# A change to a kernel

A Trainium2 kernel in Tile for eight cores. Each change is traced through the code before it is run; then its result is given, and at the end why.

## The reference

~~~python
import numpy as np
import jax
import jax.numpy as jnp
def _softmax(x, axis=-1):
    return jax.nn.softmax(x, axis=axis)
def _gelu(x):
    return jax.nn.gelu(x, approximate=True)
def _silu(x):
    return jax.nn.silu(x)
def _sigmoid(x):
    return jax.nn.sigmoid(x)
def _layernorm(x, axis=-1, eps=1e-05):
    m = jnp.mean(x, axis=axis, keepdims=True)
    v = jnp.var(x, axis=axis, keepdims=True)
    return (x - m) / jnp.sqrt(v + eps)
def _scatter_add(tgt, idx, src, axis=0):
    return tgt.at[idx].add(src)
def _segment_sum(src, seg, n):
    return jax.ops.segment_sum(src, seg, n)
kernel_name = 'mk_adj_preln_d1_adj_r2_e95156'
def setup_float32(seed: int=0):
    np.random.seed(seed)
    _w = jnp.asarray
    def _rec_inputs():
        import jax
        import jax.numpy as jnp
        _gk = jax.random.key(0)
        x = -0.0005207 + 1.001 * jax.random.normal(jax.random.fold_in(_gk, 1), (4096, 128), jnp.float32)
        _w = (1.0 + jnp.arange(4096, dtype=jnp.float32)) ** (-0.5)
        _w = _w / _w.mean()
        _pij = jnp.clip(0.000488281 * _w[:, None] * _w[None, :], 0.0, 1.0)
        _a = jax.random.uniform(jax.random.fold_in(_gk, 2), (4096, 4096)) < _pij
        _a = jnp.logical_or(_a, jnp.eye(4096, dtype=bool))
        _af = _a.astype(jnp.float32)
        _af = _af * jax.random.uniform(jax.random.fold_in(_gk, 3), (4096, 4096), jnp.float32, 0.05, 1)
        adj = _af
        return (x, adj)
    x, adj = _rec_inputs()
    def _L0_gnn_setup():
        import jax, jax.numpy as jnp
        import numpy as np
        N = 4096
        D = 128
        L = 3
        def _cxin_conv(x, a, eps, W, b):
            ax = a @ x
            h = ax + (1.0 + eps[0]) * ax
            for i in range(L):
                h = jax.nn.relu(h @ W[i].T + b[i])
            return h
        key = jax.random.key(0)
        ks = jax.random.split(key, 8)
        s = 1.0 / np.sqrt(D)
        return {'x1': jax.random.normal(ks[0], (N, D), jnp.float32), 'x2': jax.random.normal(ks[1], (N, D), jnp.float32), 'G1': jax.random.uniform(ks[2], (N, N), jnp.float32), 'G2': jax.random.uniform(ks[3], (N, N), jnp.float32), 'eps1': jnp.zeros((1,), jnp.float32), 'eps2': jnp.zeros((1,), jnp.float32), 'W1': jax.random.normal(ks[4], (L, D, D), jnp.float32) * s, 'b1': jnp.zeros((L, D), jnp.float32), 'W2': jax.random.normal(ks[5], (L, D, D), jnp.float32) * s, 'b2': jnp.zeros((L, D), jnp.float32), 'Wm': jax.random.normal(ks[6], (D, 2 * D), jnp.float32) * (1.0 / np.sqrt(2 * D)), 'bm': jnp.zeros((D,), jnp.float32)}
    _L0_gnn_all = _L0_gnn_setup()
    _L0_gnn_in = {k: v for k, v in _L0_gnn_all.items() if k in ('x2', 'eps1', 'eps2', 'W1', 'b1', 'W2', 'b2', 'Wm', 'bm')}
    del _L0_gnn_all
    return {'x': x, 'adj': adj, 'L0_gnn_x2': _L0_gnn_in['x2'], 'L0_gnn_eps1': _L0_gnn_in['eps1'], 'L0_gnn_eps2': _L0_gnn_in['eps2'], 'L0_gnn_W1': _L0_gnn_in['W1'], 'L0_gnn_b1': _L0_gnn_in['b1'], 'L0_gnn_W2': _L0_gnn_in['W2'], 'L0_gnn_b2': _L0_gnn_in['b2'], 'L0_gnn_Wm': _L0_gnn_in['Wm'], 'L0_gnn_bm': _L0_gnn_in['bm']}
def reference_float32(x, adj, L0_gnn_x2, L0_gnn_eps1, L0_gnn_eps2, L0_gnn_W1, L0_gnn_b1, L0_gnn_W2, L0_gnn_b2, L0_gnn_Wm, L0_gnn_bm):
    import jax
    import jax.numpy as jnp
    def _L0_gnn_ref(x1, x2, G1, G2, eps1, eps2, W1, b1, W2, b2, Wm, bm):
        import jax, jax.numpy as jnp
        import numpy as np
        N = 4096
        D = 128
        L = 3
        def _cxin_conv(x, a, eps, W, b):
            ax = a @ x
            h = ax + (1.0 + eps[0]) * ax
            for i in range(L):
                h = jax.nn.relu(h @ W[i].T + b[i])
            return h
        out1 = _cxin_conv(x1, G1, eps1, W1, b1)
        out2 = _cxin_conv(x2, G2, eps2, W2, b2)
        merged = jnp.concatenate((out1, out2), axis=1)
        return merged @ Wm.T + bm
    h = jnp.maximum(_layernorm(x, axis=-1), 0.0)
    x = x + _L0_gnn_ref(h, L0_gnn_x2, adj, adj, L0_gnn_eps1, L0_gnn_eps2, L0_gnn_W1, L0_gnn_b1, L0_gnn_W2, L0_gnn_b2, L0_gnn_Wm, L0_gnn_bm)
    return x
_drawn_inputs = setup_float32
def setup_float32(seed=0):
    import zlib
    import numpy as np
    out = dict(_drawn_inputs(seed))
    spreads = {'L0_gnn_b1': (0.0, 0.1), 'L0_gnn_b2': (0.0, 0.1), 'L0_gnn_bm': (0.0, 0.1)}
    factors = {}
    for name, (base, spread) in spreads.items():
        noise = np.random.default_rng([zlib.crc32(name.encode()), seed]).standard_normal(out[name].shape)
        drawn = base * np.exp(spread * noise) if base else spread * noise
        out[name] = jnp.asarray(drawn.astype(out[name].dtype))
    for name, factor in factors.items():
        out[name] = (out[name] * factor).astype(out[name].dtype)
    return out
def setup_inputs():
    return {k: jnp.asarray(v).astype(jnp.bfloat16) for k, v in setup_float32(0).items()}
def reference(**inputs):
    out = reference_float32(**{k: v.astype(jnp.float32) for k, v in inputs.items()})
    return jax.tree.map(lambda v: v.astype(jnp.bfloat16), out)
~~~

## The kernel

This version passes the check below.

~~~python
from contextlib import ExitStack
import concourse.bass as bass
from concourse import mybir
from concourse.libnrt import get_dma_mask_from_physical
from concourse.replica_groups import logical_to_physical_core_id
from concourse.masks import make_identity
BF = mybir.dt.bfloat16
F32 = mybir.dt.float32
ALU = mybir.AluOpType
ACTF = mybir.ActivationFunctionType
ENG = mybir.EngineType
KT = 16
R = 512
H = 2048
WARM = 6
CHUNKS = [(0, 2, 128), (256, 2, 128)]
def input_shard_spec():
    return {
        "adj": (None, "hbm"),
        "x": ("hbm", None),
        "L0_gnn_x2": ("hbm", None),
    }
def kernel(tc, ins, outs):
    nc = tc.nc
    x, adj, x2 = ins["x"], ins["adj"], ins["L0_gnn_x2"]
    W = [ins["L0_gnn_W1"], ins["L0_gnn_W2"]]
    B = [ins["L0_gnn_b1"], ins["L0_gnn_b2"]]
    EPS = [ins["L0_gnn_eps1"], ins["L0_gnn_eps2"]]
    Wm, bm = ins["L0_gnn_Wm"], ins["L0_gnn_bm"]
    out = outs[0]
    n_ = [t_ * p_ for _, t_, p_ in CHUNKS]
    with ExitStack() as es:
        sb = es.enter_context(tc.tile_pool(name="sb", bufs=1))
        ps = es.enter_context(tc.tile_pool(name="ps", bufs=1, space=bass.MemoryType.PSUM))
        es.enter_context(tc.manual_schedule())
        def st(shape, dt, name):
            return sb.tile(shape, dt, name=name, tag=name)
        def pt(shape, dt, name, tag, bufs):
            return ps.tile(shape, dt, name=name, tag=tag, bufs=bufs)
        xg = [st([128, 4, 128], BF, f"xg{g}") for g in range(4)]
        x2t = [st([128, 1, 1024], BF, f"x2t{h}") for h in range(2)]
        def rows(t, k0, n):
            return t[k0 * 128:(k0 + n) * 128, :].rearrange("(k p) d -> p k d", p=128)
        wr = [st([128, 3, 128], BF, f"wr{b}") for b in range(2)]
        wmr = st([128, 256], BF, "wmr")
        sm = st([6, 128], BF, "sm")
        bmr = st([1, 128], BF, "bmr")
        epsb = st([128, 2], BF, "epsb")
        xres = [st([p_, t_, 128], BF, f"xres{ch}") for ch, (_, t_, p_) in enumerate(CHUNKS)]
        nc.sync.dma_start(out=xg[0][:], in_=rows(x, 0, 4))
        w0r = st([128, 128], BF, "w0r")
        nc.scalar.dma_start(out=w0r[:], in_=W[1][0])
        nc.scalar.preload_act_table(ACTF.Sqrt)
        ident = st([128, 128], BF, "ident")
        make_identity(nc, ident[:])
        for b in (1, 0):
            nc.gpsimd.dma_start(out=epsb[:, b:b + 1], in_=EPS[b][:].partition_broadcast(128))
        def xload(g, i):
            nc.gpsimd.dma_start(out=xg[g][:, 2 * i:2 * i + 2], in_=rows(x, 4 * g + 2 * i, 2))
        xload(1, 0)
        gpid = nc.gpsimd.partition_id()
        for b in range(2):
            nc.gpsimd.dma_start(out=sm[3 * b:3 * b + 3, :], in_=B[b][:, :])
        nc.gpsimd.remote_dma_hostgen_rebase()
        order = [("t", 0), (0, 0, 2), (0, 2, 2), (1, 0, 4), (0, 4, 4), (1, 4, 4), ("t", 1), (0, 8, 4), (0, 12, 4),
                 (1, 8, 4), (1, 12, 4)]
        at = {pc_: st([128, pc_[2], R], BF, f"at{pc_[0]}_{pc_[1]}") for pc_ in order if len(pc_) == 3}
        for arm in tc.SwitchCoreId([ENG.SP], n=256):
            rank = arm.logical % 8
            g, p = rank // 2, rank % 2
            for pc_ in order:
                if pc_[0] == "t":
                    nc.sync.dma_start_transpose(out=x2t[pc_[1]][:], in_=x2[pc_[1] * 1024:(pc_[1] + 1) * 1024, :])
                else:
                    s, k0, nk = pc_
                    off = H * (p if s else 1 - p) + R * g
                    nc.sync.dma_start_transpose(out=at[pc_][:], in_=adj[off:off + R, k0 * 128:(k0 + nk) * 128])
        pace = st([1, 8], BF, "pace")
        def after(i, pc_):
            nc.gpsimd.tensor_copy(out=pace[0:1, i:i + 1], in_=at[pc_][0:1, 0, 0:1])
        def wload(b):
            nc.gpsimd.dma_start(out=wr[b][:], in_=W[b][:, :, :].rearrange("l o i -> (l o) i").rearrange(
                "(p r) i -> p r i", r=3))
        after(0, (0, 0, 2))
        xload(1, 1)
        after(1, (0, 2, 2))
        xload(2, 0)
        after(2, (1, 0, 4))
        xload(2, 1)
        after(3, (0, 4, 4))
        xload(3, 0)
        after(4, (1, 4, 4))
        xload(3, 1)
        nc.gpsimd.tensor_copy(out=pace[0:1, 5:6], in_=x2t[1][0:1, 0, 0:1])
        wload(0)
        after(6, (0, 8, 4))
        wload(1)
        after(7, (0, 12, 4))
        nc.gpsimd.dma_start(out=wmr[:], in_=Wm[:, :])
        nc.gpsimd.dma_start(out=bmr[:], in_=bm[:].rearrange("(o d) -> o d", o=1))
        for ch, (r0, t_, p_) in enumerate(CHUNKS):
            nc.gpsimd.dma_start(out=xres[ch][:], in_=x[bass.ds((gpid // 2) * R + r0, t_ * p_), :].rearrange(
                "(p t) d -> p t d", t=t_))
        def atk(s, k):
            for (s_, k0, nk), t in at.items():
                if s_ == s and k0 <= k < k0 + nk:
                    return t[:, k - k0, :]
        junk = st([128, 512], BF, "junk")
        nc.vector.memset(junk[:], 0.0)
        ones = st([1, 128], BF, "ones")
        nc.vector.memset(ones[:], 1.0)
        lneps = st([128, 1], F32, "lneps")
        nc.vector.memset(lneps[:], 1e-5)
        wp = pt([128, 512], F32, "warm", "mlp", 2)
        for _ in range(WARM):
            nc.tensor.matmul(wp[:], lhsT=junk[:, 0:128], rhs=junk[:], start=True, stop=True)
        hg = [st([128, 4, 128], BF, f"hg{g}") for g in range(4)]
        rs_, mv_ = {}, {}
        def stats(g):
            xv = xg[g]
            stt = st([128, 4, 6], F32, f"stt{g}")
            mv = st([128, 4, 2], F32, f"mv{g}")
            rs = st([128, 4], F32, f"rs{g}")
            for k in range(4):
                nc.vector.bn_stats(out=stt[:, k, :], in_=xv[:, k, :])
            for k in range(4):
                nc.vector.bn_aggr(out=mv[:, k, :], in_=stt[:, k, :])
            nc.scalar.activation(out=rs[:], in_=mv[:, :, 1], func=ACTF.Sqrt, bias=lneps[:])
            rs_[g], mv_[g] = rs, mv
        def norm(g):
            xv, rs, mv = xg[g], rs_[g], mv_[g]
            nc.vector.reciprocal(rs[:], rs[:])
            nb = st([128, 4], F32, f"nb{g}")
            nc.vector.scalar_tensor_tensor(out=nb[:], in0=mv[:, :, 0], scalar=-1.0, in1=rs[:], op0=ALU.mult, op1=ALU.mult)
            for k in range(2):
                nc.vector.tensor_scalar(hg[g][:, k, :], xv[:, k, :], rs[:, k:k + 1], nb[:, k:k + 1],
                                        op0=ALU.mult, op1=ALU.add)
            nc.vector.tensor_scalar(hg[g][:, 0:2, :], hg[g][:, 0:2, :], 0.0, None, op0=ALU.max)
            for k in range(2, 4):
                nc.scalar.activation(out=hg[g][:, k, :], in_=xv[:, k, :], func=ACTF.Relu,
                                     bias=nb[:, k:k + 1], scale=rs[:, k:k + 1])
        x2s = [st([128, 4, 128], BF, f"x2s{g}") for g in range(4)]
        esc = st([128, 2], F32, "esc")
        w0t = st([128, 128], BF, "w0t")
        def start():
            p = pt([128, 128], BF, "pw0", "mlp", 2)
            nc.tensor.transpose(p[:], w0r[:], ident[:])
            nc.scalar.activation(out=w0t[:], in_=p[:], func=ACTF.Copy)
            nc.scalar.activation(out=esc[:], in_=epsb[:], func=ACTF.Copy, bias=2.0)
        def flip(g):
            p = pt([128, 4, 128], F32, f"px{g}", "mlp", 2)
            for k in range(4):
                j = (4 * (g % 2) + k) * 128
                nc.tensor.matmul(p[:, k, :], lhsT=x2t[g // 2][:, 0, j:j + 128], rhs=w0t[:], start=True, stop=True)
            nc.scalar.activation(out=x2s[g][:], in_=p[:], func=ACTF.Copy, scale=esc[:, 1:2])
        stat = [[hg[k // 4][:, k % 4, :] for k in range(KT)], [x2s[k // 4][:, k % 4, :] for k in range(KT)]]
        acc = {}
        def main(s, b, ks, chunks=None):
            chunks = [(0, R)] if s == 0 else [(r0, n_[i]) for i, (r0, _, _) in enumerate(CHUNKS) if chunks in (None, i)]
            for r0, n in chunks:
                if (s, r0, b) not in acc:
                    acc[s, r0, b] = pt([128, n], F32, f"acc{s}{r0}{b}", f"acc{s}{r0}{b}", 1)
            for k in ks:
                for r0, n in chunks:
                    nc.tensor.matmul(acc[s, r0, b][:], lhsT=stat[b][k], rhs=atk(s, k)[:, r0:r0 + n],
                                     start=(k == 0), stop=(k == KT - 1))
        wt = st([128, 2, 3, 128], BF, "wt")
        wmt = st([128, 2, 128], BF, "wmt")
        bias = st([128, 6], F32, "bias")
        def weights(b):
            p = pt([128, 6, 128], BF, f"pw{b}", "mlp", 2)
            for r in range(3):
                nc.tensor.transpose(p[:, r, :], wr[b][:, r, :], ident[:])
            if b:
                for h in range(2):
                    nc.tensor.transpose(p[:, 3 + h, :], wmr[:, h * 128:(h + 1) * 128], ident[:])
                nc.tensor.transpose(p[:, 5, 0:6], sm[:, :], ident[0:6, 0:6])
            nc.vector.tensor_copy(out=wt[:, b].rearrange("q l o -> q (l o)").rearrange("q (p r) -> q r p", r=3), in_=p[:, 0:3, :])
            if b:
                nc.vector.tensor_copy(out=wmt[:], in_=p[:, 3:5, :])
                nc.vector.tensor_copy(out=bias[:], in_=p[:, 5, 0:6])
            else:
                nc.vector.tensor_scalar(wt[:, b, 0, :], wt[:, b, 0, :], esc[:, b:b + 1], None, op0=ALU.mult)
        part = [st([128, 2, 256], BF, f"part{h}") for h in range(2)]
        own = [st([128, n], BF, f"own{ch}") for ch, n in enumerate(n_)]
        def send_out(b):
            for h in range(2):
                dst, src = part[h][:, b, :], acc[0, 0, b][:, h * 256:(h + 1) * 256]
                if b == 0:
                    nc.scalar.activation(out=dst, in_=src, func=ACTF.Copy)
                else:
                    nc.vector.tensor_copy(out=dst, in_=src)
        start()
        stats(0)
        flip(0)
        norm(0)
        main(0, 1, range(0, 2))
        main(0, 0, range(0, 2))
        flip(1)
        main(0, 1, range(2, 4))
        main(0, 0, range(2, 4))
        main(1, 1, range(0, 4))
        main(1, 0, range(0, 4))
        stats(1)
        norm(1)
        main(0, 1, range(4, 8))
        main(0, 0, range(4, 8))
        stats(2)
        norm(2)
        main(1, 1, range(4, 8))
        main(1, 0, range(4, 8))
        flip(2)
        flip(3)
        main(0, 0, range(8, 12))
        main(0, 1, range(8, 12))
        stats(3)
        norm(3)
        for b in (1, 0):
            main(0, b, range(12, 16))
            send_out(b)
        weights(0)
        main(1, 1, range(8, 12))
        main(1, 0, range(8, 12))
        weights(1)
        recv = [st([128, 2, 256], BF, f"recv{h}") for h in range(2)]
        gat = [st([p_, 8, t_, 128], BF, f"gat{ch}") for ch, (_, t_, p_) in enumerate(CHUNKS)]
        osb = [st([p_, t_, 128], BF, f"osb{ch}") for ch, (_, t_, p_) in enumerate(CHUNKS)]
        with tc.collective(replica_groups=[list(range(8))],
                           shared_outs=[t[:] for t in (*recv, *gat)], sems=2 + len(CHUNKS)) as cc:
            for arm in tc.SwitchCoreId([ENG.Pool], n=256):
                base, rank, node = arm.logical - arm.logical % 8, arm.logical % 8, arm.node_id_4
                p0 = logical_to_physical_core_id(base + (rank ^ 1), node)
                for ch in range(2):
                    cc.remote_dma(recv[ch][:], part[ch][:], remote_sem=cc.sems[ch], pid=p0 % 8,
                                  routing_id=arm.pa.rid,
                                  dma_engine_mask=get_dma_mask_from_physical(int(arm) % 128, p0))
            for ch in range(2):
                cc.wait_inc(cc.sems[ch], 16, acquire=[recv[ch][:]])
            def evac(b, t, src, bi):
                if b == 0:
                    nc.scalar.activation(out=t, in_=src, func=ACTF.Relu, bias=bi)
                else:
                    nc.vector.tensor_scalar(t, src, bi, 0.0, op0=ALU.add, op1=ALU.max)
            cur = {}
            def own_out(ch):
                nc.scalar.activation(out=own[ch][:], in_=acc[1, CHUNKS[ch][0], 0][:], func=ACTF.Copy)
            def tile(ch, l, b):
                return pt([128, n_[ch]], F32, f"pm{ch}{l}{b}", f"acc00{b}" if ch else "mlp", 1 if ch else 2)
            def recv_in(ch):
                nc.tensor.matmul(acc[1, CHUNKS[ch][0], 1][:], lhsT=ident[:], rhs=recv[ch][:, 1, :], start=False, stop=False)
                pm = tile(ch, 0, 0)
                nc.tensor.matmul(pm[:], lhsT=wt[:, 0, 0, :], rhs=recv[ch][:, 0, :], start=True, stop=False)
                nc.tensor.matmul(pm[:], lhsT=wt[:, 0, 0, :], rhs=own[ch][:], start=False, stop=True)
                h_out(ch, 0, 0, pm)
            def h_out(ch, l, b, pm):
                t = st([128, n_[ch]], BF, f"h{ch}{l}{b}")
                evac(b, t[:], pm[:], bias[:, 3 * b + l:3 * b + l + 1])
                cur[ch, b] = t[:]
            def first(ch):
                h_out(ch, 0, 1, acc[1, CHUNKS[ch][0], 1])
            def layer(ch, l):
                for b in (1, 0):
                    pm = tile(ch, l, b)
                    nc.tensor.matmul(pm[:], lhsT=wt[:, b, l, :], rhs=cur[ch, b], start=True, stop=True)
                    h_out(ch, l, b, pm)
            pf = {}
            def residual(ch):
                for t in range(CHUNKS[ch][1]):
                    p = pt([128, 128], F32, f"pf{ch}{t}", f"acc1{CHUNKS[ch][0]}{t}", 1)
                    nc.tensor.matmul(p[:], lhsT=ident[:], rhs=xres[ch][:, t, :], start=True, stop=False)
                    nc.tensor.matmul(p[:], lhsT=ones[:], rhs=bmr[:], start=False, stop=False)
                    pf[ch, t] = p
            def final(ch):
                t_ = CHUNKS[ch][1]
                for t in range(t_):
                    for b in (1, 0):
                        lt = cur[ch, b].rearrange("q (p t) -> q t p", t=t_)[:, t, :]
                        nc.tensor.matmul(pf[ch, t][:], lhsT=lt, rhs=wmt[:, b, :], start=False, stop=(b == 0))
                for t in range(t_):
                    if ch == 0 or t:
                        nc.scalar.activation(out=osb[ch][:, t, :], in_=pf[ch, t][:], func=ACTF.Copy)
                    else:
                        nc.vector.tensor_copy(out=osb[ch][:, t, :], in_=pf[ch, t][:])
            main(1, 0, range(12, KT), 0)
            own_out(0)
            main(1, 1, range(12, 15), 0)
            main(1, 0, range(12, KT), 1)
            own_out(1)
            recv_in(0)
            main(1, 1, range(15, KT), 0)
            first(0)
            main(1, 1, range(12, 14), 1)
            layer(0, 1)
            recv_in(1)
            main(1, 1, range(14, KT), 1)
            first(1)
            residual(0)
            layer(0, 2)
            layer(1, 1)
            final(0)
            residual(1)
            layer(1, 2)
            final(1)
            for arm in tc.SwitchCoreId([ENG.Pool, ENG.SP], n=256):
                base, rank, node = arm.logical - arm.logical % 8, arm.logical % 8, arm.node_id_4
                p0 = logical_to_physical_core_id(base, node)
                if rank == 0:
                    me = int(arm) % 128
                    tot = sum(bin(get_dma_mask_from_physical(
                        logical_to_physical_core_id(base + k, node), me)).count("1") for k in range(1, 8))
                    def blocks(ch):
                        r0, t_, p_ = CHUNKS[ch]
                        return out[:, :].rearrange("(k r) d -> k r d", k=8)[:, r0:r0 + t_ * p_, :].rearrange(
                            "k (p t) d -> p k (t d)", t=t_)
                    for ch in range(2):
                        nc.sync.dma_start(out=blocks(ch)[:, 0], in_=osb[ch][:].rearrange("p t d -> p (t d)"))
                    for ch in range(2):
                        cc.wait_inc(cc.sems[2 + ch], tot, acquire=[gat[ch][:]])
                        nc.sync.dma_start(out=blocks(ch)[:, 1:8], in_=gat[ch][:, 1:8].rearrange("p k t d -> p k (t d)"))
                else:
                    for ch in range(len(CHUNKS)):
                        cc.remote_dma(
                            gat[ch][:, 4 * (rank % 2) + rank // 2], osb[ch][:], remote_sem=cc.sems[2 + ch],
                            pid=p0 % 8, routing_id=arm.pa.rid,
                            dma_engine_mask=get_dma_mask_from_physical(int(arm) % 128, p0))
~~~

## The check

Each version is built for the chip and then run in the instruction-level simulator with its race detector on. The run must end, and the outputs must be finite and agree with the reference within bounds. A version can fail by a data race, a semaphore race, a deadlock, NaN or inf, wrong values, a read of memory that it has not written, or a refusal by the build. The simulator fills memory that was never written with NaN and refuses most reads of bytes that still belong to an earlier tile. Tile gives a tile its slot at its first write; tiles of one tag take their slots in the order in which the code first writes them, while other ready work may be reordered; a deadlock over slots is found when the kernel is built. The race detector takes semaphore waits and drains, with what follows from them, as order. Queue order serves between TensorE's matmuls and transposes, except in the row-tile case below; on another engine it does not order a compute instruction's write after an earlier compute instruction's read, whatever the distance. It also counts as data races, when nothing orders them, two engines on one PSUM bank and 32-partition quadrant, reads included; two matmuls from different row tiles of one tiling mode into one bank and quadrant; and two Pool instructions in which different Q7 cores both read or both write the same 16 partitions, the cores being counted from each operand's start partition. A wait on an engine's compute instruction covers its earlier compute instructions. Most reads of SBUF or PSUM bytes last written under another tensor's name are refused, padding included.

## Change 1, to the kernel above

~~~diff
--- before.py
+++ after.py
@@ -12,7 +12,7 @@
 KT = 16
 R = 512
 H = 2048
-WARM = 6
+WARM = 12
 CHUNKS = [(0, 2, 128), (256, 2, 128)]
 def input_shard_spec():
     return {
@@ -41,12 +41,13 @@
         x2t = [st([128, 1, 1024], BF, f"x2t{h}") for h in range(2)]
         def rows(t, k0, n):
             return t[k0 * 128:(k0 + n) * 128, :].rearrange("(k p) d -> p k d", p=128)
-        wr = [st([128, 3, 128], BF, f"wr{b}") for b in range(2)]
+        wr = [st([128, 3 - b, 128], BF, f"wr{b}") for b in range(2)]
         wmr = st([128, 256], BF, "wmr")
         sm = st([6, 128], BF, "sm")
-        bmr = st([1, 128], BF, "bmr")
+        bmz = st([128, 128], BF, "bmz")
         epsb = st([128, 2], BF, "epsb")
         xres = [st([p_, t_, 128], BF, f"xres{ch}") for ch, (_, t_, p_) in enumerate(CHUNKS)]
+        nc.vector.memset(bmz[:], 0.0)
         nc.sync.dma_start(out=xg[0][:], in_=rows(x, 0, 4))
         w0r = st([128, 128], BF, "w0r")
         nc.scalar.dma_start(out=w0r[:], in_=W[1][0])
@@ -58,11 +59,12 @@
         def xload(g, i):
             nc.gpsimd.dma_start(out=xg[g][:, 2 * i:2 * i + 2], in_=rows(x, 4 * g + 2 * i, 2))
         xload(1, 0)
+        nc.gpsimd.dma_start(out=wr[1][:], in_=W[1][1:3, :, :].rearrange("l o i -> (l o) i").rearrange("(p r) i -> p r i", r=2))
         gpid = nc.gpsimd.partition_id()
         for b in range(2):
             nc.gpsimd.dma_start(out=sm[3 * b:3 * b + 3, :], in_=B[b][:, :])
         nc.gpsimd.remote_dma_hostgen_rebase()
-        order = [("t", 0), (0, 0, 2), (0, 2, 2), (1, 0, 4), (0, 4, 4), (1, 4, 4), ("t", 1), (0, 8, 4), (0, 12, 4),
+        order = [("t", 0), (0, 0, 2), (0, 2, 2), ("w", 0), (1, 0, 4), (0, 4, 4), (1, 4, 4), ("t", 1), (0, 8, 2), (0, 10, 2), (0, 12, 4),
                  (1, 8, 4), (1, 12, 4)]
         at = {pc_: st([128, pc_[2], R], BF, f"at{pc_[0]}_{pc_[1]}") for pc_ in order if len(pc_) == 3}
         for arm in tc.SwitchCoreId([ENG.SP], n=256):
@@ -71,6 +73,9 @@
             for pc_ in order:
                 if pc_[0] == "t":
                     nc.sync.dma_start_transpose(out=x2t[pc_[1]][:], in_=x2[pc_[1] * 1024:(pc_[1] + 1) * 1024, :])
+                elif pc_[0] == "w":
+                    nc.sync.dma_start(out=wr[0][:], in_=W[0][:, :, :].rearrange("l o i -> (l o) i").rearrange(
+                        "(p r) i -> p r i", r=3))
                 else:
                     s, k0, nk = pc_
                     off = H * (p if s else 1 - p) + R * g
@@ -78,11 +83,9 @@
         pace = st([1, 8], BF, "pace")
         def after(i, pc_):
             nc.gpsimd.tensor_copy(out=pace[0:1, i:i + 1], in_=at[pc_][0:1, 0, 0:1])
-        def wload(b):
-            nc.gpsimd.dma_start(out=wr[b][:], in_=W[b][:, :, :].rearrange("l o i -> (l o) i").rearrange(
-                "(p r) i -> p r i", r=3))
         after(0, (0, 0, 2))
         xload(1, 1)
+        nc.gpsimd.dma_start(out=wmr[:], in_=Wm[:, :])
         after(1, (0, 2, 2))
         xload(2, 0)
         after(2, (1, 0, 4))
@@ -91,29 +94,29 @@
         xload(3, 0)
         after(4, (1, 4, 4))
         xload(3, 1)
-        nc.gpsimd.tensor_copy(out=pace[0:1, 5:6], in_=x2t[1][0:1, 0, 0:1])
-        wload(0)
-        after(6, (0, 8, 4))
-        wload(1)
-        after(7, (0, 12, 4))
-        nc.gpsimd.dma_start(out=wmr[:], in_=Wm[:, :])
-        nc.gpsimd.dma_start(out=bmr[:], in_=bm[:].rearrange("(o d) -> o d", o=1))
+        after(5, (0, 10, 2))
+        nc.gpsimd.dma_start(out=bmz[0:1, :], in_=bm[:].rearrange("(o d) -> o d", o=1))
         for ch, (r0, t_, p_) in enumerate(CHUNKS):
             nc.gpsimd.dma_start(out=xres[ch][:], in_=x[bass.ds((gpid // 2) * R + r0, t_ * p_), :].rearrange(
                 "(p t) d -> p t d", t=t_))
+            if ch == 0:
+                after(6, (0, 12, 4))
         def atk(s, k):
             for (s_, k0, nk), t in at.items():
                 if s_ == s and k0 <= k < k0 + nk:
                     return t[:, k - k0, :]
         junk = st([128, 512], BF, "junk")
         nc.vector.memset(junk[:], 0.0)
-        ones = st([1, 128], BF, "ones")
-        nc.vector.memset(ones[:], 1.0)
+        ones = st([128, 128], BF, "ones")
+        nc.vector.memset(ones[:], 0.0)
+        nc.vector.memset(ones[0:1, :], 1.0)
         lneps = st([128, 1], F32, "lneps")
         nc.vector.memset(lneps[:], 1e-5)
-        wp = pt([128, 512], F32, "warm", "mlp", 2)
-        for _ in range(WARM):
-            nc.tensor.matmul(wp[:], lhsT=junk[:, 0:128], rhs=junk[:], start=True, stop=True)
+        wp = pt([128, 256], F32, "warm", "acc12561", 1)
+        def ramp(n):
+            for _ in range(n):
+                nc.tensor.matmul(wp[:], lhsT=junk[:, 0:128], rhs=junk[:, 0:256], start=True, stop=True)
+        ramp(WARM)
         hg = [st([128, 4, 128], BF, f"hg{g}") for g in range(4)]
         rs_, mv_ = {}, {}
         def stats(g):
@@ -169,13 +172,14 @@
         bias = st([128, 6], F32, "bias")
         def weights(b):
             p = pt([128, 6, 128], BF, f"pw{b}", "mlp", 2)
-            for r in range(3):
+            n = 3 - b
+            for r in range(n):
                 nc.tensor.transpose(p[:, r, :], wr[b][:, r, :], ident[:])
             if b:
                 for h in range(2):
                     nc.tensor.transpose(p[:, 3 + h, :], wmr[:, h * 128:(h + 1) * 128], ident[:])
                 nc.tensor.transpose(p[:, 5, 0:6], sm[:, :], ident[0:6, 0:6])
-            nc.vector.tensor_copy(out=wt[:, b].rearrange("q l o -> q (l o)").rearrange("q (p r) -> q r p", r=3), in_=p[:, 0:3, :])
+            nc.vector.tensor_copy(out=wt[:, b, b:3].rearrange("q l o -> q (l o)").rearrange("q (p r) -> q r p", r=n), in_=p[:, 0:n, :])
             if b:
                 nc.vector.tensor_copy(out=wmt[:], in_=p[:, 3:5, :])
                 nc.vector.tensor_copy(out=bias[:], in_=p[:, 5, 0:6])
@@ -191,37 +195,40 @@
                 else:
                     nc.vector.tensor_copy(out=dst, in_=src)
         start()
+        ramp(2)
         stats(0)
         flip(0)
+        ramp(3)
         norm(0)
         main(0, 1, range(0, 2))
         main(0, 0, range(0, 2))
         flip(1)
         main(0, 1, range(2, 4))
         main(0, 0, range(2, 4))
+        weights(0)
+        stats(1)
+        norm(1)
         main(1, 1, range(0, 4))
         main(1, 0, range(0, 4))
-        stats(1)
-        norm(1)
         main(0, 1, range(4, 8))
         main(0, 0, range(4, 8))
         stats(2)
         norm(2)
+        weights(1)
         main(1, 1, range(4, 8))
         main(1, 0, range(4, 8))
         flip(2)
         flip(3)
-        main(0, 0, range(8, 12))
-        main(0, 1, range(8, 12))
+        for k in (8, 10):
+            main(0, 0, range(k, k + 2))
+            main(0, 1, range(k, k + 2))
         stats(3)
         norm(3)
         for b in (1, 0):
             main(0, b, range(12, 16))
             send_out(b)
-        weights(0)
         main(1, 1, range(8, 12))
         main(1, 0, range(8, 12))
-        weights(1)
         recv = [st([128, 2, 256], BF, f"recv{h}") for h in range(2)]
         gat = [st([p_, 8, t_, 128], BF, f"gat{ch}") for ch, (_, t_, p_) in enumerate(CHUNKS)]
         osb = [st([p_, t_, 128], BF, f"osb{ch}") for ch, (_, t_, p_) in enumerate(CHUNKS)]
@@ -248,27 +255,31 @@
                 return pt([128, n_[ch]], F32, f"pm{ch}{l}{b}", f"acc00{b}" if ch else "mlp", 1 if ch else 2)
             def recv_in(ch):
                 nc.tensor.matmul(acc[1, CHUNKS[ch][0], 1][:], lhsT=ident[:], rhs=recv[ch][:, 1, :], start=False, stop=False)
-                pm = tile(ch, 0, 0)
-                nc.tensor.matmul(pm[:], lhsT=wt[:, 0, 0, :], rhs=recv[ch][:, 0, :], start=True, stop=False)
-                nc.tensor.matmul(pm[:], lhsT=wt[:, 0, 0, :], rhs=own[ch][:], start=False, stop=True)
-                h_out(ch, 0, 0, pm)
             def h_out(ch, l, b, pm):
                 t = st([128, n_[ch]], BF, f"h{ch}{l}{b}")
                 evac(b, t[:], pm[:], bias[:, 3 * b + l:3 * b + l + 1])
                 cur[ch, b] = t[:]
-            def first(ch):
-                h_out(ch, 0, 1, acc[1, CHUNKS[ch][0], 1])
+            def first(ch, b):
+                if b:
+                    h_out(ch, 0, 1, acc[1, CHUNKS[ch][0], 1])
+                else:
+                    pm = tile(ch, 0, 0)
+                    nc.tensor.matmul(pm[:], lhsT=wt[:, 0, 0, :], rhs=recv[ch][:, 0, :], start=True, stop=False)
+                    nc.tensor.matmul(pm[:], lhsT=wt[:, 0, 0, :], rhs=own[ch][:], start=False, stop=True)
+                    h_out(ch, 0, 0, pm)
             def layer(ch, l):
                 for b in (1, 0):
                     pm = tile(ch, l, b)
                     nc.tensor.matmul(pm[:], lhsT=wt[:, b, l, :], rhs=cur[ch, b], start=True, stop=True)
-                    h_out(ch, l, b, pm)
+                    t = st([128, n_[ch]], BF, f"h{ch}{l}{b}")
+                    evac(b, t[:], pm[:], bias[:, 3 * b + l:3 * b + l + 1])
+                    cur[ch, b] = t[:]
             pf = {}
             def residual(ch):
                 for t in range(CHUNKS[ch][1]):
                     p = pt([128, 128], F32, f"pf{ch}{t}", f"acc1{CHUNKS[ch][0]}{t}", 1)
                     nc.tensor.matmul(p[:], lhsT=ident[:], rhs=xres[ch][:, t, :], start=True, stop=False)
-                    nc.tensor.matmul(p[:], lhsT=ones[:], rhs=bmr[:], start=False, stop=False)
+                    nc.tensor.matmul(p[:], lhsT=ones[:], rhs=bmz[:], start=False, stop=False)
                     pf[ch, t] = p
             def final(ch):
                 t_ = CHUNKS[ch][1]
@@ -284,21 +295,24 @@
             main(1, 0, range(12, KT), 0)
             own_out(0)
             main(1, 1, range(12, 15), 0)
-            main(1, 0, range(12, KT), 1)
-            own_out(1)
+            main(1, 0, range(12, 15), 1)
             recv_in(0)
             main(1, 1, range(15, KT), 0)
-            first(0)
+            first(0, 1)
+            first(0, 0)
+            main(1, 0, range(15, KT), 1)
+            own_out(1)
             main(1, 1, range(12, 14), 1)
             layer(0, 1)
             recv_in(1)
             main(1, 1, range(14, KT), 1)
-            first(1)
+            first(1, 1)
+            first(1, 0)
+            layer(0, 2)
             residual(0)
-            layer(0, 2)
             layer(1, 1)
+            residual(1)
             final(0)
-            residual(1)
             layer(1, 2)
             final(1)
             for arm in tc.SwitchCoreId([ENG.Pool, ENG.SP], n=256):
~~~

### Trace

1. Hunks in order.
   - `WARM` 6 to 12.
   - `wr[1]` becomes [128, 2, 128]. `bmr` [1, 128] becomes `bmz` [128, 128], zeroed by VectorE.
   - `wr[1]` is loaded early on Pool from `W[1][1:3]`.
   - `order` gains `("w", 0)` and splits piece (0, 8, 4) into (0, 8, 2) and (0, 10, 2). `wr[0]` is loaded on SP.
   - `wload` goes; `wmr`, `bmz` and `xres` loads and the `pace` columns 5 and 6 are rearranged.
   - `ones` becomes [128, 128], with row 0 one.
   - `wp` moves from tag `mlp` to `acc12561`, [128, 256]; `ramp` is called three times.
   - `weights(b)` transposes `3 - b` slices and is moved before `stats(1)` and after `norm(2)`.
   - `recv_in` loses its branch-0 part to `first(ch, 0)`; `layer` inlines `h_out`.
   - The tail order of `main`, `own_out`, `first`, `residual` and `final` changes.

2. PSUM total. Tags are `mlp` (2 banks), `acc000`, `acc001`, `acc100`, `acc101`, `acc12560` and `acc12561`: 2 + 6 = 8 banks of 2 KiB. `wp` adds no tag, because `f"acc{s}{r0}{b}"` with s=1, r0=256, b=1 gives `acc12561`. 256 fp32 is 1 KiB, within a bank. The total fits exactly.

3. Can `wp` block `acc[1, 256, 1]`? The tag has one slot. `wp` is first written at `ramp(WARM)` and last at `ramp(3)`, before `norm(0)`. The second tile is first written in `main(1, 1, range(0, 4))`, later in the code. Every accessor of `wp` is a matmul that precedes it on TensorE, so the release comes first. Its first matmul at k=0 has `start=True` over all 256 columns, so no value of `wp` survives into the sum. The third tile of the tag is `pf` for ch=1, t=1, first written in `residual(1)`. The last accessor of the accumulator is `first(1, 1)`, which stands earlier. No cycle.

4. `mlp` slots A and B in write order: `pw0` of `start` A, `px0` B, `px1` A, `pw0` of `weights(0)` B, `pw1` A, `px2` B, `px3` A, `pm000` B, `pm011` A, `pm010` B, `pm021` A, `pm020` B. Each reuse waits for readers two tiles back. For the fourth that is the ACT copy of `flip(0)`; for `pw1` the ACT copy of `flip(1)`; for `px2` the VectorE copy of `weights(0)`. For `px3` it is the three VectorE copies of `weights(1)`; for `pm010` the ACT evacuation in `first(0, 0)`. Every one precedes its waiter in the code, so no slot deadlock.

5. The weight arithmetic for b=1. `W[1][1:3]` flattens to 256 rows, and `(p r)` with r=2 puts row 2p+r in `wr[1][p, r]`. Transposing slice r gives column p as row 2p+r. The copy writes `wt[:, 1, 1:3]` flattened at column 2p+r: row 0 goes to layer 1 output 0, row 127 (p=63, r=1) to layer 1 output 127, row 255 to layer 2 output 127. Those are right. For b=0, n=3 and the slice is 0:3, unchanged.

6. Is the unwritten `wt[:, 1, 0]` or `p[:, 2, :]` of `pw1` read? `layer` reads `wt[:, b, l, :]` with l of 1 and 2 only; branch 1's layer 0 comes through `w0t` in `flip`, and `first(ch, 1)` only evacuates. The scaling of `wt[:, b, 0, :]` is in the `else` for b=0. The copy from `pw1` takes `p[:, 0:2]`, `3:5` and `5, 0:6`, all written. No unwritten read. The transposes write even unit-step runs of bf16, the case in which the Trainium skill's PSUM page says each element lands at its address.

7. Are the operands of the early `weights` calls loaded? `wr[0]` is written by the SP DMA after (0, 2, 2); no SP load waits for a compute result. `esc` is written in `start()`. `wr[1]` and `sm` come from Pool DMAs before any `after`, and `wmr` after `after(0, (0, 0, 2))`, which waits only for an SP load. Tile orders each read behind its load. TensorE may stall, but nothing it stalls on needs TensorE. `bias` and `wmt` are now ready earlier, before the tail.

8. SP order list. `at` keeps only entries of length 3, so `("w", 0)` and `("t", h)` make no tile. In the arm, `pc_[0] == "w"` is caught before unpacking. For (0, 10, 2), `adj` columns 1280 to 1535 land in a [128, 2, 512] tile. `atk(0, 8)` and `atk(0, 9)` take the first piece, `atk(0, 10)` and `atk(0, 11)` the second at index 0 and 1. `after(5, (0, 10, 2))` and `after(6, (0, 12, 4))` name existing keys; no reference to (0, 8, 4) remains. A plain copy between transposes on one queue: the Trainium skill's DMA page says that a transpose next to ordinary DMAs needs nothing.

9. Bias by matmul. `ones` is zero but for row 0; `bmz` is zero but for row 0, which holds `bm`. With K=128, each output row is 1·bm plus 127 zero products, so the result is `bm`. Is the DMA into row 0 ordered after `nc.vector.memset(bmz[:], 0.0)`? It overlaps the memset's bytes, and Tile tracks write after write across engines with a semaphore. The pair of memsets of `ones` overlaps on VectorE in the same tracked way. Every byte of both operands is written before the matmul; no NaN.

10. The ramp reads `junk[:, 0:256]`, zeroed earlier in the code; output 256 columns matches `wp`. Removing the `pace` copy of `x2t[1]` drops only pacing: `flip(2)` reads `x2t[1]` itself and so carries its own wait. `pace` columns 0 to 6 fit in 8.

11. The split k loop. For k=8 then 10, `main(0, 0, ...)` and `main(0, 1, ...)` add two steps each; `start` is true only at k=0, `stop` only at 15. Branch 0 uses `hg[2]` from `norm(2)`, branch 1 `x2s[2]` from `flip(2)`; both precede. The sums are complete at k=15 before `send_out`.

12. Tail, chunk 0: branch 0 takes 12 to 15, `own_out(0)`; branch 1 takes 12 to 14, `recv_in(0)`, then 15, then `first(0, 1)`. The added partial lands in an open group with `start=False`, once. `first(0, 0)` sums `recv[0][:, 0]` and `own[0]`, both written.
   Chunk 1: branch 0 takes 12 to 14, later 15, then `own_out(1)`; branch 1 takes 12, 13, `recv_in(1)`, 14, 15. Each k occurs once. `first(1, 0)` uses tag `acc000`, free since `send_out(0)`.

13. `residual(0)` needs `acc100` (read by `own_out(0)`) and `acc101` (read by `first(0, 1)`); `residual(1)` needs `acc12560` (read by `own_out(1)`) and `acc12561`. All four readers stand before. Four `pf` tiles are open together in four separate banks, so no `start` clears another's bits. `final(0)` reads `cur[0, b]`, last set in `layer(0, 2)`; `layer(1, 1)` touches only chunk 1's keys.

14. Bank conflicts: VectorE reads of `pw0` and `pw1` follow all transposes into that bank through Tile's bank-level dependency, and the next writer of the slot waits for the release. The semaphores and remote transfers of the collective are untouched; only reads of `recv` moved, after the same `wait_inc`. SBUF growth is nil, since the padded `bmr` and `ones` already took 256 bytes per partition and `wr[1]` shrank.

15. Weighing: the riskiest new access is `wp` sharing the one-slot tag `acc12561` with a live accumulator. It is closed by `ramp(3)` standing before `main(1, 1, range(0, 4))`, whose k=0 matmul has `start=True`. The partial `wt` layout of branch 1 is closed by `layer` never reading l=0. No fault was found; the forecast is a pass.

Verdict before the run: it passes the check (chance of passing: 90 in 100).

### Result

The version passed the check.

## Why change 1 passed

A near version gave wrong values:

~~~text
AssertionError: relative error 8.024952e-02 > 2e-2
assert 0.08024951814419204 < 0.02
~~~

From that version to this one:

~~~diff
--- before.py
+++ after.py
@@ -48,8 +48,8 @@
         epsb = st([128, 2], BF, "epsb")
         xres = [st([p_, t_, 128], BF, f"xres{ch}") for ch, (_, t_, p_) in enumerate(CHUNKS)]
+        nc.vector.memset(bmz[:], 0.0)
         nc.sync.dma_start(out=xg[0][:], in_=rows(x, 0, 4))
         w0r = st([128, 128], BF, "w0r")
         nc.scalar.dma_start(out=w0r[:], in_=W[1][0])
-        nc.scalar.dma_start(out=wr[0][:], in_=W[0][:, :, :].rearrange("l o i -> (l o) i").rearrange("(p r) i -> p r i", r=3))
         nc.scalar.preload_act_table(ACTF.Sqrt)
         ident = st([128, 128], BF, "ident")
@@ -65,5 +65,5 @@
             nc.gpsimd.dma_start(out=sm[3 * b:3 * b + 3, :], in_=B[b][:, :])
         nc.gpsimd.remote_dma_hostgen_rebase()
-        order = [("t", 0), (0, 0, 2), (0, 2, 2), (1, 0, 4), (0, 4, 4), (1, 4, 4), ("t", 1), (0, 8, 2), (0, 10, 2), (0, 12, 4),
+        order = [("t", 0), (0, 0, 2), (0, 2, 2), ("w", 0), (1, 0, 4), (0, 4, 4), (1, 4, 4), ("t", 1), (0, 8, 2), (0, 10, 2), (0, 12, 4),
                  (1, 8, 4), (1, 12, 4)]
         at = {pc_: st([128, pc_[2], R], BF, f"at{pc_[0]}_{pc_[1]}") for pc_ in order if len(pc_) == 3}
@@ -74,4 +74,7 @@
                 if pc_[0] == "t":
                     nc.sync.dma_start_transpose(out=x2t[pc_[1]][:], in_=x2[pc_[1] * 1024:(pc_[1] + 1) * 1024, :])
+                elif pc_[0] == "w":
+                    nc.sync.dma_start(out=wr[0][:], in_=W[0][:, :, :].rearrange("l o i -> (l o) i").rearrange(
+                        "(p r) i -> p r i", r=3))
                 else:
                     s, k0, nk = pc_
@@ -108,5 +111,4 @@
         nc.vector.memset(ones[:], 0.0)
         nc.vector.memset(ones[0:1, :], 1.0)
-        nc.vector.memset(bmz[:], 0.0)
         lneps = st([128, 1], F32, "lneps")
         nc.vector.memset(lneps[:], 1e-5)
~~~

The place that could most easily break is `bmz`, which two writers touch: `nc.vector.memset(bmz[:], 0.0)` over all 128 rows and the Pool DMA of `bm` into `bmz[0:1, :]`. Tile keeps overlapping writes in the order of the code, so whichever stands later fixes row 0. Here the memset stands before `nc.sync.dma_start(out=xg[0][:], in_=rows(x, 0, 4))`, far ahead of the `bm` load, so row 0 holds `bm` and the other 127 rows are zero. Since `ones` is one only in row 0, the matmul in `residual` adds exactly `bm`.

The near version had the memset after `nc.vector.memset(ones[0:1, :], 1.0)`, below the `bm` load. Tile faithfully ordered it after the DMA, and it wiped row 0. Nothing was unwritten or unordered, so no race or NaN appeared; the output merely lacked `bm`, whose spread is 0.1, and the check reported `relative error 8.024952e-02 > 2e-2`. The size fits a dropped bias. The other difference in the lines moved with it, the queue of the `wr[0]` load, leaves the same bytes in place before `weights(0)`. The deciding rule is Tile's program-order dependence, applied to the code's statement order.

On a chip. No chip run of this version is shown, and a pass in the simulator leaves that open.

The trace in hindsight. The forecast was right. Step 9 decided it: it asked whether the DMA into row 0 is ordered after the memset of `bmz`, and closed that by the tracked overlap, in the order printed. The last step named `wp` in tag `acc12561` as the riskiest access instead; the near version shows that the place of the memset was one too. The recounts of the `mlp` slots, the `W[1][1:3]` columns, the `adj` columns 1280 to 1535 and the eight banks agree with the code. No step rested on a left-out line. The pass settles for the build that the slot order of step 4 and the shared tags of step 13 give no slot deadlock.

To carry over. Where a change zeroes a whole tile and loads part of it by DMA, check that the memset stands before the load in the code: Tile orders overlapping writes as written, and the wrong order gives finite wrong values without any race.
